# A change to a kernel

A Trainium2 kernel in raw Bass. Each change is traced through the code before it is run; then its result is given, and at the end why.

## The inputs

From the reference program:

~~~python
kernel_name = 'mk_adj_resnorm_d1_adj_r2_d5b27e'
_drawn_inputs = setup_inputs
def setup_inputs(seed: int=0):
    np.random.seed(seed)
    _w = jnp.asarray
    def _rec_inputs():
        import jax
        import jax.numpy as jnp
        _gk = jax.random.key(seed)
        x = -0.0001538 + 1 * jax.random.normal(jax.random.fold_in(_gk, 1), (128, 128, 384), jnp.float32)
        _a = jax.random.bernoulli(jax.random.fold_in(_gk, 2), 0.03125, (128, 128, 128))
        _a = jnp.logical_or(_a, jnp.eye(128, dtype=bool))
        adj = _a
        return (x, adj)
    x, adj = _rec_inputs()
    def _L0_gnn_setup():
        import jax, jax.numpy as jnp
        import numpy as np
        B, S, H = (4, 1024, 384)
        NUM_HEADS = 6
        HEAD_SIZE = H // NUM_HEADS
        NEG = -9000000000000000.0
        def _heads(x):
            b, s, _ = x.shape
            return x.reshape(b, s, NUM_HEADS, HEAD_SIZE).transpose(0, 2, 1, 3)
        key = jax.random.key(seed)
        ks = jax.random.split(key, 10)
        seq_inputs = jax.random.normal(ks[0], (B, S, H), dtype=jnp.float32)
        gm = jax.random.randint(ks[1], (B, S, S), 0, 2) > 0
        graph_mask = gm | jnp.eye(S, dtype=bool)[None]
        sc = 1.0 / np.sqrt(H)
        Wq = jax.random.normal(ks[2], (H, H), dtype=jnp.float32) * sc
        bq = jnp.zeros((H,), dtype=jnp.float32)
        Wk = jax.random.normal(ks[3], (H, H), dtype=jnp.float32) * sc
        bk = jnp.zeros((H,), dtype=jnp.float32)
        Wv = jax.random.normal(ks[4], (H, H), dtype=jnp.float32) * sc
        bv = jnp.zeros((H,), dtype=jnp.float32)
        Wf = jax.random.normal(ks[5], (H, H), dtype=jnp.float32) * sc
        bf = jnp.zeros((H,), dtype=jnp.float32)
        return {'seq_inputs': seq_inputs, 'Wq': Wq, 'bq': bq, 'Wk': Wk, 'bk': bk, 'Wv': Wv, 'bv': bv, 'Wf': Wf, 'bf': bf, 'graph_mask': graph_mask}
    _L0_gnn_all = _L0_gnn_setup()
    _L0_gnn_in = {k: v for k, v in _L0_gnn_all.items() if k in ('Wq', 'bq', 'Wk', 'bk', 'Wv', 'bv', 'Wf', 'bf')}
    del _L0_gnn_all
    return {'x': x, 'adj': adj, 'L0_gnn_Wq': _L0_gnn_in['Wq'], 'L0_gnn_bq': _L0_gnn_in['bq'], 'L0_gnn_Wk': _L0_gnn_in['Wk'], 'L0_gnn_bk': _L0_gnn_in['bk'], 'L0_gnn_Wv': _L0_gnn_in['Wv'], 'L0_gnn_bv': _L0_gnn_in['bv'], 'L0_gnn_Wf': _L0_gnn_in['Wf'], 'L0_gnn_bf': _L0_gnn_in['bf']}
def setup_inputs(seed=0):
    import zlib
    import numpy as np
    out = dict(_drawn_inputs(seed))
    spreads = {'L0_gnn_bq': (0.0, 0.1),
     'L0_gnn_bk': (0.0, 0.1),
     'L0_gnn_bv': (0.0, 0.1),
     'L0_gnn_bf': (0.0, 0.1)}
    factors = {}
    for name, (base, spread) in spreads.items():
        noise = np.random.default_rng([zlib.crc32(name.encode()), seed]).standard_normal(out[name].shape)
        drawn = base * np.exp(spread * noise) if base else spread * noise
        out[name] = jnp.asarray(drawn.astype(out[name].dtype))
    for name, factor in factors.items():
        out[name] = (out[name] * factor).astype(out[name].dtype)
    return out
~~~

## The kernel

This version passes the check below. Parts that the changes do not touch are left out, as marked.

~~~python
from contextlib import ExitStack
import concourse.bass as bass
from concourse import mybir
ALU = mybir.AluOpType
ACT = mybir.ActivationFunctionType
AX = mybir.AxisListType
F32 = mybir.dt.float32
F32R = mybir.dt.float32r
U8 = mybir.dt.uint8
P = 128
BATCH = 128
SEQ = 128
HID = 384
HEADS = 6
HEAD = HID // HEADS
KC = HID // P
MATS = HEADS // 2
GROUP = 4
GTOK = GROUP * SEQ
GROUPS = BATCH // GROUP
LAST = GROUPS - 1
TURN = 2
BANK = 512
BLK = 32
BLOCKS = SEQ // BLK
MASKED = -9000000000000000.0
LOWEST = -3.0e38
SCALE = 1.0 / HEAD ** 0.5
EPS = 1e-5
RING = TURN * GROUP
BY_MATMUL = TURN * GROUP
BY_VECTOR = tuple(range(BATCH - 5, BATCH))
TURNED_HERE = (BATCH - 2, BATCH - 1)
TURNS = GROUPS // TURN - 1
QK_JOBS = [("q", 0), ("k", 0), ("q", 1), ("k", 1), ("k", 2), ("q", 2)]
CTX_BANKS = (0, 3, 1, 4)
NJ = len(QK_JOBS)
HALF = NJ // 2
WARM_UPS = (10, 4)
DMA = 16
def real(g, count=GROUPS):
    return not isinstance(g, int) or 0 <= g < count
def past(eng, sem, n, per=1):
    value = (n + 1) * per
    if isinstance(value, int) and value <= 0:
        return
    eng.wait_ge(sem, value)
def run_steps(eng, step, first=0, turns=TURNS):
    for g in range(first, TURN):
        step(g // TURN, g % TURN)
    with eng.Fori(1, turns) as i:
        for c in range(TURN):
            step(i, c)
    for g in range(turns * TURN, LAST):
        step(g // TURN, g % TURN)
def attention_block(nc, x, adj, wq, bq, wk, bk, wv, bv, wf, bf, out):
    ctx = ExitStack()
    with ctx:
        def sb(name, shape, dt=F32):
            return ctx.enter_context(nc.sbuf_tensor(name, shape, dt))
        def sem(name):
            return ctx.enter_context(nc.semaphore(name))
# ... lines 63 to 67 left out
        xT_lo = sb("xT_lo", [P, TURN, KC, GTOK], F32R)
        w_hi = {m: sb(f"w{m}_hi", [P, KC, HID], F32R) for m in "qkvf"}
        w_lo = {m: sb(f"w{m}_lo", [P, KC, HID], F32R) for m in "qkvf"}
        qT = sb("qT", [P, TURN, MATS, GTOK])
        kT = sb("kT", [P, TURN, MATS, GTOK])
# ... lines 73 to 79 left out
        inv_sum = sb("inv_sum", [P, GROUP, HEADS])
        p_turned = sb("p_turned", [P, 2, BLOCKS, HEADS, BLK])
        pT = sb("pT", [P, GROUP, BLOCKS, HEADS, BLK])
        p_out = nc.dram_tensor("p_out", (RING, P, HEADS * SEQ), F32).ap()
        cT_hi = sb("cT_hi", [P, GROUP, KC, SEQ], F32R)
        cT_lo = sb("cT_lo", [P, GROUP, KC, SEQ], F32R)
        y_sb = sb("y_sb", [P, GROUP, HID])
        w_raw = {"q": y_sb[:, 0:KC, :]}
        for m, later in (("v", probs[:, 0:2, :, :].rearrange("p e h k -> p (e h k)")),
                         ("k", probs[:, 2:4, :, :].rearrange("p e h k -> p (e h k)")),
                         ("f", pT[:, :, :, :, :].rearrange("p n a h j -> p (n a h j)"))):
            w_raw[m] = later[:, 0:KC * HID].rearrange("p (c n) -> p c n", n=HID)
        stats = sb("stats", [P, GROUP, 6])
        mean_var = sb("mean_var", [P, 3 * GROUP, 2])
        var_eps = sb("var_eps", [P, 3 * GROUP, 1])
        rstd = sb("rstd", [P, 3 * GROUP, 1])
        minus_half = sb("minus_half", [P, 1])
        ident = sb("ident", [P, P])
        bq_col = sb("bq_col", [P, KC])
        bk_col = sb("bk_col", [P, KC])
        bv_col = sb("bv_col", [P, KC])
        ones = sb("ones", [P, P])
        bv_rows = sb("bv_rows", [P, KC, HID])
        bf_row = sb("bf_row", [P, HID])
        bias_row = sb("bias_row", [P, HID])
        def ps(name, banks):
            return ctx.enter_context(nc.psum_tensor(name, [P, banks * BANK], F32))
        scores_ps = ps("scores_ps", 6)
        work_ps = [ps("work_ps0", 1), ps("work_ps1", 1)]
        def apart(eng):
            eng.nop(nofuse=True)
        def score_cols(e, h):
            tile = e * MATS + h // 2
            first = (h % 2 * MATS + tile // 4) * BANK + tile % 4 * SEQ
            return slice(first, first + SEQ)
        def ctx_bank(e):
            bank = CTX_BANKS[e]
            return scores_ps[:, bank * BANK:(bank + 1) * BANK]
        bias_bank = scores_ps[:, 5 * BANK:5 * BANK + HID]
        def stats_slot(e, n):
            late = n // GROUP - LAST + 2 if isinstance(n, int) else 0
            return max(late, 0) * GROUP + e
        def y_slot(e, n):
            if isinstance(n, int) and n >= LAST * GROUP:
                return qT[:, 0, :, :].rearrange("p m t -> p (m t)")[:, e * HID:(e + 1) * HID]
            if isinstance(n, int) and n >= (LAST - 1) * GROUP:
                return xT[:, e, :, :].rearrange("p k s -> p (k s)")
            return y_sb[:, e, :]
        def turned_bank(e, half):
            return work_ps[half] if e == GROUP - 1 else scores_ps[:, (2 + half * MATS) * BANK:(3 + half * MATS) * BANK]
        def tokens(e):
            return slice(e * SEQ, (e + 1) * SEQ)
        def chunks(ap):
            return ap[:, 0:HID].rearrange("p (c s) -> p c s", c=KC)
        def by_matmul(n):
            return isinstance(n, int) and n < BY_MATMUL
        def xT_bank(e):
            return scores_ps[:, e * BANK:(e + 1) * BANK]
        def xT_source(e, n):
            return chunks(xT_bank(e)) if by_matmul(n) else xT[:, e, :, :]
        x_loaded = [sem(f"x_loaded{n}") for n in range(RING)]
        x_blocks_loaded = [sem(f"x_blocks_loaded{n}") for n in range(TURN)]
# ... lines 142 to 174 left out
        y_aggr = sem("y_aggr")
        var_ready = sem("var_ready")
        cT_hi_ready = sem("cT_hi_ready")
        xT_hi_ready = sem("xT_hi_ready")
        exp_done = sem("exp_done")
        v_copied = sem("v_copied")
        qk_copied = sem("qk_copied")
        masked_ready = sem("masked_ready")
        x_biased = sem("x_biased")
        probs_ready = sem("probs_ready")
        rstd_ready = sem("rstd_ready")
        y_ready = sem("y_ready")
        last_y_ready = sem("last_y_ready")
        def first_of(i, c):
            return (TURN * i + c) * GROUP
        def load_weight_rows(eng, m, w, k):
            eng.dma_start(w_raw[m][:, k, :], w[k * P:(k + 1) * P, :]).then_inc(w_part_loaded[m][k], DMA)
        def load_weight_part(eng, m, w, k):
            cols = slice(k * P, (k + 1) * P)
            eng.dma_start(w_raw[m][:, :, cols], w[:, cols].rearrange("(c p) n -> p c n", p=P)
                          ).then_inc(w_part_loaded[m][k], DMA)
        def part(m, k):
            return (slice(k, k + 1), slice(0, HID)) if m == "v" else (slice(0, KC), slice(k * P, (k + 1) * P))
        def load_bias_column(eng, dst, b, loaded):
            eng.dma_start(dst[:, :], b.rearrange("(c p) -> p c", p=P), allow_slow_non_contiguous=True
                          ).then_inc(loaded, DMA)
        block = ctx.enter_context(nc.Block())
        @block.sync
        def _(sp):
            def load_x(n, slot):
                past(sp, x_biased, n - RING)
                if isinstance(n, int):
                    past(sp, xT_done, min(n - RING, BY_MATMUL - 1))
                sp.dma_start(x_in[:, slot, :], x[bass.ds(n, 1), :, :].rearrange("b p d -> p (b d)")
                             ).then_inc(x_loaded[slot], DMA)
            def load_x_blocks(i, c, moves):
                g, slot = TURN * i + c, c % TURN
                if moves[0] == 0:
                    past(sp, x_turned, (g - 2) * GROUP + GROUP - 1 - BY_MATMUL)
                rows = x[bass.ds(g * GROUP, GROUP), :, :].rearrange("n (a j) d -> j (n a) d", j=BLK)
                for m in moves:
                    k, b = m // BLOCKS, m % BLOCKS
                    first = k * P + b * BLK
                    sp.dma_start(x_blocks[b * BLK:(b + 1) * BLK, slot, k, :, :],
                                 rows[:, :, first:first + BLK]).then_inc(x_blocks_loaded[slot], DMA)
            def load_adj(i, c):
                g, slot = TURN * i + c, c % TURN
                past(sp, masked_ready, (g - 2) * GROUP + GROUP - 1)
                sp.dma_start(adj_u8[:, slot, :, :],
                             adj[bass.ds(g * 2 * (GROUP // 2), GROUP), :, :].rearrange("b q k -> q b k")
                             ).then_inc(adj_loaded[slot], DMA)
            def store_blocks(c, e, n):
                past(sp, blocks_turned, n)
                sp.dma_start(p_out[c * GROUP + e], p_turned[:, e % 2, :, :, :].rearrange("p b h j -> p (b h j)")
                             ).then_inc(p_stored[e % 2], DMA)
            def load_blocks(i, c, e, n):
                past(sp, p_stored[e % 2], 2 * (TURN * i + c) + e // 2, per=DMA)
                past(sp, ctx_done, n - GROUP)
                for b in range(BLOCKS):
                    sp.dma_start(pT[b * BLK:(b + 1) * BLK, e, :, :, :].rearrange("i a h j -> i a (h j)"),
                                 p_out[c * GROUP + e].rearrange("(a i) (b f) -> b i a f", a=BLOCKS, b=BLOCKS)[b]
                                 ).then_inc(pT_landed[e], DMA)
            def store_y(e, n):
                if isinstance(n, int) and n in BY_VECTOR:
                    sp.wait_ge(last_y_ready, BY_VECTOR.index(n) + 1)
                else:
                    past(sp, y_ready, n)
                sp.dma_start(out[bass.ds(n, 1), :, :].rearrange("b p d -> p (b d)"), y_slot(e, n)
                             ).then_inc(y_stored[e], DMA)
            def step(i, c):
                g, n = TURN * i + c, first_of(i, c)
                if real(g + 3) and not by_matmul(n + 3 * GROUP):
                    load_x_blocks(i, c + 3, range(0, 4))
                if real(g - 2):
                    for e in (2, 3):
                        store_y(e, n - 2 * GROUP + e)
                if real(g + 2):
                    load_adj(i, c + 2)
                if real(g + 1) and not by_matmul(n + GROUP):
                    for e in range(GROUP):
                        load_x(n + GROUP + e, (c + 1) % TURN * GROUP + e)
                if real(g):
                    store_blocks(c, 0, n)
                if real(g + 3) and not by_matmul(n + 3 * GROUP):
                    load_x_blocks(i, c + 3, range(4, 8))
                if real(g):
                    load_blocks(i, c, 0, n)
                    store_blocks(c, 1, n + 1)
                if real(g + 3) and not by_matmul(n + 3 * GROUP):
                    load_x_blocks(i, c + 3, range(8, 12))
                if real(g):
# ... lines 266 to 270 left out
                    for e in (0, 1):
                        store_y(e, n - GROUP + e)
            def beginning():
                load_x(0, 0)
                load_weight_rows(sp, "v", wv, 1)
                for n in range(1, GROUP):
                    load_x(n, n)
                load_weight_part(sp, "k", wk, 0)
                load_bias_column(sp, bq_col, bq, qk_biases_loaded)
                load_bias_column(sp, bk_col, bk, qk_biases_loaded)
                load_weight_part(sp, "k", wk, 1)
                load_weight_part(sp, "q", wq, 2)
                for n in range(GROUP, BY_MATMUL):
                    load_x(n, n)
                load_bias_column(sp, bv_col, bv, vf_biases_loaded)
                sp.dma_start(bf_row[:, :], bf.rearrange("(a n) -> a n", a=1).broadcast_to([P, HID])
                             ).then_inc(vf_biases_loaded, DMA)
                sp.dma_start(w_raw["f"][:, :, :], wf.rearrange("(c p) n -> p c n", p=P)).then_inc(wf_loaded, DMA)
            def ending():
                n = LAST * GROUP
                store_y(2, n - 2 * GROUP + 2)
                for e in (0, 1):
                    store_blocks(LAST % TURN, e, n + e)
                    load_blocks(LAST // TURN, LAST % TURN, e, n + e)
                store_y(3, n - 2 * GROUP + 3)
                for e in range(GROUP):
                    store_y(e, n - GROUP + e)
                for e in range(GROUP):
                    store_y(e, n + e)
            beginning()
            run_steps(sp, step, -2, TURNS - 1)
            ending()
            for slot in range(GROUP):
                sp.wait_ge(y_stored[slot], DMA * GROUPS)
        @block.tensor
        def _(pe):
            def split_product(dst, pairs, done, n_chunks=KC):
                for k in range(n_chunks):
                    s_hi, s_lo, m_hi, m_lo = pairs(k)
                    nc.tensor.matmul(dst, s_hi, m_hi, start=k == 0, stop=False)
                    nc.tensor.matmul(dst, s_hi, m_lo, start=False, stop=False)
                    last = nc.tensor.matmul(dst, s_lo, m_hi, start=False, stop=k == n_chunks - 1)
                last.then_inc(done, 1)
            def scores(i, c):
                g, n = TURN * i + c, first_of(i, c)
                past(pe, qk_copied, g, per=NJ)
                past(pe, y_added, n - GROUP - 1)
                if isinstance(g, int) and g == 0:
                    pe.wait_ge(xT_split, BY_MATMUL)
                for e in range(GROUP):
                    if isinstance(g, int) and g == 0 and e == 2:
                        pe.wait_ge(bias_row_ready, 1)
                    for h in range(HEADS):
                        rows = slice(h % 2 * HEAD, (h % 2 + 1) * HEAD)
                        last = nc.tensor.matmul(scores_ps[:, score_cols(e, h)], qT[rows, c, h // 2, tokens(e)],
                                                kT[rows, c, h // 2, tokens(e)], start=True, stop=True)
                    last.then_inc(scores_done, 1)
            def ctx_product(i, c, e):
                g, n = TURN * i + c, first_of(i, c) + e
                past(pe, v_copied, n)
                if isinstance(n, int) and n in TURNED_HERE:
                    pe.wait_ge(pT_copied, 2 * (TURNED_HERE.index(n) + 1))
                else:
                    past(pe, pT_landed[e], g, per=BLOCKS * DMA)
                if isinstance(g, int) and g == LAST:
                    past(pe, y_added, n - GROUP)
                else:
                    past(pe, max_found, first_of(i, c) + GROUP + max(e, 1) - (e == 3))
                dst = ctx_bank(e)
                for h in range(HEADS):
                    half = h % 2 * HEAD
                    last = nc.tensor.matmul(dst[half:half + HEAD, h // 2 * SEQ:(h // 2 + 1) * SEQ],
                                            v_sb[:, c % TURN * GROUP + e, h * HEAD:(h + 1) * HEAD],
                                            pT[:, e, :, h, :], start=True, stop=True)
                last.then_inc(ctx_done, 1)
            def out_product(e, n):
                if isinstance(n, int) and n == 0:
                    pe.wait_ge(w_split["f"], KC)
                pe.wait_ge(cT_split, n + 1)
                split_product(ctx_bank(e)[:, 0:HID], lambda k: (
                    cT_hi[:, e, k, :], cT_lo[:, e, k, :], w_hi["f"][:, k, :], w_lo["f"][:, k, :]), out_done)
            def qk_product(i, c, j):
                mat, m = QK_JOBS[j]
                g, n = TURN * i + c, first_of(i, c)
                if isinstance(g, int) and g == 0:
                    pe.wait_ge(w_split[mat], m + 1)
                past(pe, xT_split, n + GROUP - 1)
                if j < 2:
                    past(pe, v_copied, max(n - GROUP, 0) + 2 + j if isinstance(n, int) else n - GROUP + 2 + j)
                else:
                    past(pe, qk_copied, g * NJ + j - 2)
                split_product(work_ps[j % 2][:, :], lambda k: (
                    w_hi[mat][:, k, m * P:(m + 1) * P], w_lo[mat][:, k, m * P:(m + 1) * P],
                    xT_hi[:, c % TURN, k, :], xT_lo[:, c % TURN, k, :]), qk_done)
            def v_operands(c, e):
                return lambda k: (xT_hi[:, c % TURN, k, tokens(e)], xT_lo[:, c % TURN, k, tokens(e)],
                                  w_hi["v"][:, k, :], w_lo["v"][:, k, :])
            def v_product(i, c, e):
                g, n = TURN * i + c, first_of(i, c) + e
                past(pe, xT_split, n)
                if e >= 2:
                    past(pe, v_copied, n - 2)
                elif not isinstance(g, int) or g > 0:
                    past(pe, qk_copied, g * NJ + NJ - 2 + e)
                split_product(work_ps[e % 2][:, 0:HID], v_operands(c, e), v_done)
            def first_v():
                pe.wait_ge(xT_split, 1)
                dst = work_ps[0][:, 0:HID]
                for k in range(KC):
                    x_hi, x_lo, v_hi, v_lo = v_operands(0, 0)(k)
                    pe.wait_ge(w_split["v"], k + 1)
                    nc.tensor.matmul(dst, x_hi, v_hi, start=k == 0, stop=False)
                    nc.tensor.matmul(dst, x_hi, v_lo, start=False, stop=False)
                    last = nc.tensor.matmul(dst, x_lo, v_hi, start=False, stop=k == KC - 1)
                last.then_inc(v_done, 1)
            def transpose_x(n):
                pe.wait_ge(x_loaded[n], DMA)
                past(pe, xT_split, n - GROUP)
                for k in range(KC):
                    last = nc.tensor.transpose(xT_bank(n % GROUP)[:, k * SEQ:(k + 1) * SEQ],
                                               x_in[:, n, k * P:(k + 1) * P], ident[:, :])
                last.then_inc(xT_done, 1)
            def transpose_p(e, n):
                pe.wait_ge(probs_ready, n + 1)
                if e == GROUP - 1:
                    pe.wait_ge(v_copied, n + 1)
                for h in range(HEADS):
                    last = nc.tensor.transpose(turned_bank(e, h // MATS)[:, h % MATS * SEQ:(h % MATS + 1) * SEQ],
                                               probs[:, e, h, :], ident[:, :])
                last.then_inc(pT_done, 1)
            def warm_up(n):
                for _ in range(n):
                    nc.tensor.transpose(work_ps[1][:, 0:P], ident[:, :], ident[:, :])
            def bias_product():
                pe.wait_ge(bv_scaled, KC)
                pe.wait_ge(ones_ready, 1)
                nc.tensor.matmul(bias_bank, ones[:, :], bv_rows[:, KC - 1, :], start=True, stop=True
                                 ).then_inc(bias_mm, 1)
            def step(i, c):
# ... lines 410 to 413 left out
                if real(g - 1):
                    for e in range(GROUP):
                        ctx_product(i, c - 1, e)
                for j in range(HALF, NJ):
                    qk_product(i, c + 1, j)
                if real(g - 1):
                    for e in range(GROUP):
                        out_product(e, n - GROUP + e)
                if real(g + 1, LAST):
                    for e in range(GROUP):
                        v_product(i, c + 1, e)
            def ending():
                i, c, n = LAST // TURN, LAST % TURN, LAST * GROUP
                v_product(i, c, 0)
                scores(i, c)
                v_product(i, c, 1)
                for e in (0, 1):
                    ctx_product(i, c - 1, e)
                v_product(i, c, 2)
                for e in (2, 3):
                    ctx_product(i, c - 1, e)
                v_product(i, c, 3)
                for e in range(3):
                    out_product(e, n - GROUP + e)
                transpose_p(2, n + 2)
                out_product(3, n - GROUP + 3)
                transpose_p(3, n + 3)
                for e in range(GROUP):
                    ctx_product(i, c, e)
                for e in range(GROUP):
                    out_product(e, n + e)
            def beginning():
                pe.wait_ge(ident_ready, 2)
                warm_up(WARM_UPS[0])
                transpose_x(0)
                warm_up(WARM_UPS[1])
                transpose_x(1)
                first_v()
                transpose_x(2)
                v_product(0, 0, 1)
                transpose_x(3)
                v_product(0, 0, 2)
                v_product(0, 0, 3)
                for j in range(NJ):
                    qk_product(0, 0, j)
                    if j in (1, 3):
                        transpose_x(GROUP + j - 1)
                        transpose_x(GROUP + j)
                bias_product()
            beginning()
            run_steps(pe, step)
            ending()
        @block.vector
        def _(dve):
            def split_weight(m, k):
                chunk, cols = part(m, k)
                dve.wait_ge(w_hi_ready[m], k + 1)
                nc.vector.tensor_tensor(w_lo[m][:, chunk, cols], w_raw[m][:, chunk, cols],
                                        w_hi[m][:, chunk, cols].bitcast(F32), ALU.subtract).then_inc(w_split[m], 1)
            def round_last_ctx(e):
                n = (LAST - 1) * GROUP + e
                dve.wait_ge(ctx_done, n + 1)
                past(dve, out_done, n - GROUP)
                nc.vector.tensor_copy(cT_hi[:, e, :, :], chunks(ctx_bank(e))).then_inc(cT_hi_ready, 1)
            def split_ctx(e, n):
                dve.wait_ge(cT_hi_ready, n + 1)
                nc.vector.tensor_tensor(cT_lo[:, e, :, :], chunks(ctx_bank(e)), cT_hi[:, e, :, :].bitcast(F32),
                                        ALU.subtract).then_inc(cT_split, 1)
            def turn_x(i, c, e):
                g, n, slot = TURN * i + c, first_of(i, c) + e, c % TURN
                past(dve, x_blocks_loaded[slot], i + c // TURN - 1, per=KC * BLOCKS * DMA)
                past(dve, xT_split, n - GROUP)
                nc.vector.transpose(xT[:, e, :, :].rearrange("p k (a j) -> p k a j", a=BLOCKS),
                                    x_blocks[:, slot, :, e * BLOCKS:(e + 1) * BLOCKS, :]).then_inc(x_turned, 1)
            def split_x(c, e, n):
                par, tok = c % TURN, tokens(e)
                past(dve, xT_hi_ready, n)
                nc.vector.tensor_tensor(xT_lo[:, par, :, tok], xT_source(e, n),
                                        xT_hi[:, par, :, tok].bitcast(F32), ALU.subtract).then_inc(xT_split, 1)
            def mask_and_max(e, n):
                past(dve, scores_done, n if e == GROUP - 1 else n + 1)
                past(dve, masked_ready, n)
                past(dve, blocks_turned, n - GROUP)
                apart(dve)
                for h in range(HEADS):
                    last = nc.vector.tensor_tensor_reduce(
                        out=probs[:, e, h, :], in0=scores_ps[:, score_cols(e, h)], in1=mask_bias[:, e, :],
                        scale=SCALE, scalar=LOWEST, op0=ALU.add, op1=ALU.max,
                        accum_out=row_max[:, e, h:h + 1])
                last.then_inc(max_found, 1)
                past(dve, max_found, n)
                nc.vector.tensor_scalar(neg_max[:, e, :], row_max[:, e, :], -1.0, None, ALU.mult
                                        ).then_inc(max_negated, 1)
            def turn_blocks(i, c, e, n):
                past(dve, probs_ready, n)
                past(dve, p_stored[e % 2], 2 * (TURN * i + c) + e // 2 - 1, per=DMA)
                nc.vector.transpose(p_turned[:, e % 2, :, :, :].rearrange("p b h j -> p h b j"),
                                    probs[:, e, :, :].rearrange("p h (b k) -> p h b k", b=BLOCKS)
                                    ).then_inc(blocks_turned, 1)
            def invert_sums(e, n):
                past(dve, exp_done, n)
                past(dve, probs_ready, n - GROUP)
                nc.vector.reciprocal(inv_sum[:, e, :], row_sum[:, e, :]).then_inc(sum_inverted, 1)
            def add_residual(i, c, e, n):
                past(dve, out_done, n)
                past(dve, x_biased, n)
                if not isinstance(n, int) or n < (LAST - 1) * GROUP:
                    past(dve, y_stored[e], TURN * i + c - 1, per=DMA)
                nc.vector.tensor_tensor(y_slot(e, n), ctx_bank(e)[:, 0:HID],
                                        x_bias[:, c % TURN * GROUP + e, :], ALU.add).then_inc(y_added, 1)
            def find_stats(e, n):
                at = stats_slot(e, n)
                past(dve, y_added, n)
                nc.vector.bn_stats(stats[:, e, :], y_slot(e, n)).then_inc(y_stats, 1)
                past(dve, y_stats, n)
                if at < GROUP:
                    past(dve, y_ready, n - GROUP)
                apart(dve)
                nc.vector.bn_aggr(mean_var[:, at, :], stats[:, e, :]).then_inc(y_aggr, 1)
                past(dve, y_aggr, n)
                nc.vector.tensor_scalar(var_eps[:, at, :], mean_var[:, at, 1:2], EPS, None, ALU.add
                                        ).then_inc(var_ready, 1)
            def normalise_last(e, n):
                at = stats_slot(e, n)
                dve.wait_ge(rstd_ready, n + 1)
                nc.vector.tensor_scalar(y_slot(e, n), y_slot(e, n), mean_var[:, at, 0:1], rstd[:, at, 0:1],
                                        ALU.subtract, ALU.mult).then_inc(last_y_ready, 1)
            def step(i, c):
                g, n = TURN * i + c, first_of(i, c)
# ... lines 543 to 579 left out
            def ending():
                i, c, n = LAST // TURN, LAST % TURN, LAST * GROUP
                for e in range(3):
                    mask_and_max(e, n + e)
                invert_sums(0, n)
                split_ctx(0, n - GROUP)
                mask_and_max(3, n + 3)
                turn_blocks(i, c, 0, n)
                split_ctx(1, n - GROUP + 1)
                invert_sums(1, n + 1)
                round_last_ctx(2)
                split_ctx(2, n - GROUP + 2)
                invert_sums(2, n + 2)
                round_last_ctx(3)
                split_ctx(3, n - GROUP + 3)
                turn_blocks(i, c, 1, n + 1)
                add_residual(i, c - 1, 0, n - GROUP)
                add_residual(i, c - 1, 1, n - GROUP + 1)
                invert_sums(3, n + 3)
                find_stats(0, n - GROUP)
                add_residual(i, c - 1, 2, n - GROUP + 2)
                find_stats(1, n - GROUP + 1)
                add_residual(i, c - 1, 3, n - GROUP + 3)
                find_stats(2, n - GROUP + 2)
                split_ctx(0, n)
                find_stats(3, n - GROUP + 3)
                for e in range(1, GROUP):
                    split_ctx(e, n + e)
                for e in range(GROUP):
                    add_residual(i, c, e, n + e)
                    find_stats(e, n + e)
                    if e > 1:
                        normalise_last(3, n - GROUP + 3) if e == 2 else normalise_last(0, n)
                for e in range(1, GROUP):
                    normalise_last(e, n + e)
            def beginning():
                split_weight("v", 0)
                split_x(0, 0, 0)
                split_weight("v", 1)
                split_weight("v", 2)
                for e in range(1, GROUP):
                    split_x(0, e, e)
                split_weight("q", 0)
                split_weight("k", 0)
                split_weight("q", 1)
                for k in range(1, KC):
                    split_weight("k", k)
                split_weight("q", 2)
                for e in (0, 1):
                    split_x(1, e, GROUP + e)
                dve.wait_ge(wf_loaded, DMA)
                dve.wait_ge(vf_biases_loaded, 2 * DMA)
                nc.vector.tensor_scalar(bv_rows[:, 0, :], w_raw["f"][:, 0, :], bv_col[:, 0:1], None, ALU.mult
                                        ).then_inc(bv_scaled, 1)
                for k in range(1, KC):
                    dve.wait_ge(bv_scaled, k)
                    nc.vector.scalar_tensor_tensor(bv_rows[:, k, :], w_raw["f"][:, k, :], bv_col[:, k:k + 1],
                                                   bv_rows[:, k - 1, :], ALU.mult, ALU.add).then_inc(bv_scaled, 1)
                for e in (2, 3):
                    split_x(1, e, GROUP + e)
                for k in range(KC):
                    split_weight("f", k)
                dve.wait_ge(bias_mm, 1)
                nc.vector.tensor_tensor(bias_row[:, :], bias_bank, bf_row[:, :], ALU.add
                                        ).then_inc(bias_row_ready, 1)
            beginning()
            run_steps(dve, step)
            ending()
        @block.scalar
        def _(act):
            load_weight_rows(act, "v", wv, 0)
            load_weight_rows(act, "v", wv, 2)
            def round_weight(m, k):
                act.wait_ge(w_part_loaded[m][k], DMA)
                cols = slice(k * P, (k + 1) * P)
                nc.scalar.copy(w_hi[m][:, :, cols], w_raw[m][:, :, cols]).then_inc(w_hi_ready[m], 1)
            def round_x(c, e, n):
                if by_matmul(n):
                    act.wait_ge(xT_done, n + 1)
                else:
                    past(act, x_turned, n - BY_MATMUL)
                    past(act, v_done, n - RING)
                nc.scalar.copy(xT_hi[:, c % TURN, :, tokens(e)], xT_source(e, n)).then_inc(xT_hi_ready, 1)
            def round_ctx(e, n):
                past(act, ctx_done, n)
                past(act, out_done, n - GROUP)
                nc.scalar.copy(cT_hi[:, e, :, :], chunks(ctx_bank(e))).then_inc(cT_hi_ready, 1)
            def exps(e, n, first=0, end=HEADS):
                if first == 0:
                    act.wait_ge(max_negated, n + 1)
                for h in range(first, end):
                    last = nc.scalar.activation(probs[:, e, h, :], probs[:, e, h, :], ACT.Exp,
                                                bias=neg_max[:, e, h:h + 1], scale=1.0,
                                                accum_out=row_sum[:, e, h:h + 1])
                if end == HEADS:
                    last.then_inc(exp_done, 1)
            def copy_v(c, e, n):
                past(act, v_done, n)
                past(act, ctx_done, n - RING)
                nc.scalar.copy(v_sb[:, c % TURN * GROUP + e, :], work_ps[e % 2][:, 0:HID]).then_inc(v_copied, 1)
            def copy_qk(i, c, j):
                mat, m = QK_JOBS[j]
                g = TURN * i + c
                past(act, qk_done, g * NJ + j)
                past(act, scores_done, (g - 2) * GROUP + GROUP - 1)
                dst, col = (qT, bq_col) if mat == "q" else (kT, bk_col)
                nc.scalar.activation(dst[:, c % TURN, m, :], work_ps[j % 2][:, :], ACT.Identity,
                                     bias=col[:, m:m + 1], scale=1.0).then_inc(qk_copied, 1)
            def step(i, c):
                g, n = TURN * i + c, first_of(i, c)
                exps(0, n, end=2)
                copy_qk(i, c + 1, 0)
                exps(0, n, first=2)
                copy_qk(i, c + 1, 1)
                exps(1, n + 1)
                copy_qk(i, c + 1, 2)
                if real(g - 1):
                    for e in (0, 1):
                        round_ctx(e, n - GROUP + e)
                exps(2, n + 2, end=2)
                copy_qk(i, c + 1, 3)
                exps(2, n + 2, first=2)
                copy_qk(i, c + 1, 4)
                if real(g - 1):
                    for e in (2, 3):
                        round_ctx(e, n - GROUP + e)
                exps(3, n + 3)
                copy_qk(i, c + 1, 5)
                if real(g + 2):
                    for e in range(GROUP):
                        round_x(c, e, n + 2 * GROUP + e)
                if real(g + 1, LAST):
                    for e in range(GROUP):
                        copy_v(c + 1, e, n + GROUP + e)
            def copy_pT(e, n):
                act.wait_ge(pT_done, TURNED_HERE.index(n) + 1)
                past(act, ctx_done, n - GROUP)
                for half in range(2):
                    nc.scalar.copy(pT[:, e, :, half * MATS:(half + 1) * MATS, :].rearrange("p a h j -> p h a j"),
                                   turned_bank(e, half)[:, 0:HID].rearrange("p (h a j) -> p h a j", h=MATS, a=BLOCKS)
                                   ).then_inc(pT_copied, 1)
            def ending():
                c, n = LAST % TURN, LAST * GROUP
                copy_v(c, 0, n)
                exps(0, n)
                copy_v(c, 1, n + 1)
                round_ctx(0, n - GROUP)
                exps(1, n + 1)
                round_ctx(1, n - GROUP + 1)
                exps(2, n + 2)
                copy_v(c, 2, n + 2)
                exps(3, n + 3)
                copy_v(c, 3, n + 3)
                for e in (2, 3):
                    copy_pT(e, n + e)
                for e in range(GROUP):
                    round_ctx(e, n + e)
            def beginning():
                round_x(0, 0, 0)
                load_weight_part(act, "q", wq, 0)
                load_weight_part(act, "q", wq, 1)
                load_weight_part(act, "k", wk, 2)
                round_x(0, 1, 1)
                round_x(0, 2, 2)
                copy_v(0, 0, 0)
                round_x(0, 3, 3)
                copy_v(0, 1, 1)
                round_weight("q", 0)
                round_weight("k", 0)
                round_weight("q", 1)
                round_weight("k", 1)
                copy_v(0, 2, 2)
                round_weight("k", 2)
                copy_v(0, 3, 3)
                round_weight("q", 2)
                act.wait_ge(qk_biases_loaded, 2 * DMA)
                for half in range(2):
                    copy_qk(0, 0, 2 * half)
                    copy_qk(0, 0, 2 * half + 1)
                    for e in (2 * half, 2 * half + 1):
                        round_x(1, e, GROUP + e)
                copy_qk(0, 0, 4)
                copy_qk(0, 0, 5)
            beginning()
            run_steps(act, step)
            ending()
        @block.gpsimd
        def _(pool):
            nc.gpsimd.memset(minus_half[:, :], -0.5).then_inc(half_ready, 1)
            nc.gpsimd.memset(ident[:, :], 0.0).then_inc(ident_ready, 1)
            pool.wait_ge(ident_ready, 1)
            nc.gpsimd.affine_select(out=ident[:, :], in_=ident[:, :], compare_op=ALU.not_equal, fill=1.0,
                                    base=0, pattern=[[-1, P]], channel_multiplier=1).then_inc(ident_ready, 1)
            nc.gpsimd.memset(ones[:, :], 1.0).then_inc(ones_ready, 1)
            for m in "vf":
                for k in range(KC):
                    chunk, cols = part(m, k)
                    if m == "v":
                        pool.wait_ge(w_part_loaded["v"][k], DMA)
                    else:
                        pool.wait_ge(wf_loaded, DMA)
                    nc.gpsimd.tensor_copy(w_hi[m][:, chunk, cols], w_raw[m][:, chunk, cols]
                                          ).then_inc(w_hi_ready[m], 1)
            pool.wait_ge(half_ready, 1)
            def make_mask_bias(i, c, e):
                g, n, par = TURN * i + c, first_of(i, c) + e, c % TURN
                past(pool, adj_loaded[par], i + c // TURN, per=DMA)
                past(pool, max_found, n - GROUP)
                apart(pool)
                nc.gpsimd.tensor_scalar(mask_bias[:, e, :], adj_u8[:, par, e, :], -MASKED / SCALE,
                                        MASKED / SCALE, ALU.mult, ALU.add).then_inc(masked_ready, 1)
            def add_bias(i, c, e, n):
                slot = c * GROUP + e
                past(pool, x_loaded[slot], i, per=DMA)
                past(pool, y_added, n - RING)
                nc.gpsimd.tensor_tensor(x_bias[:, slot, :], x_in[:, slot, :], bias_row[:, :], ALU.add
                                        ).then_inc(x_biased, 1)
            def normalise_y(e, n):
                at = stats_slot(e, n)
                pool.wait_ge(var_ready, n + 1)
                nc.gpsimd.tensor_tensor(rstd[:, at, :], var_eps[:, at, :], minus_half[:, :], ALU.pow
                                        ).then_inc(rstd_ready, 1)
                if isinstance(n, int) and n in BY_VECTOR:
                    return
                pool.wait_ge(rstd_ready, n + 1)
                apart(pool)
                nc.gpsimd.tensor_scalar(y_slot(e, n), y_slot(e, n), mean_var[:, at, 0:1], rstd[:, at, 0:1],
                                        ALU.subtract, ALU.mult).then_inc(y_ready, 1)
            def normalise_probs(e, n):
                pool.wait_ge(sum_inverted, n + 1)
                nc.gpsimd.tensor_tensor(probs[:, e, :, :], probs[:, e, :, :],
                                        inv_sum[:, e, :].unsqueeze(2).broadcast_to([P, HEADS, SEQ]), ALU.mult
                                        ).then_inc(probs_ready, 1)
            def step(i, c):
                g, n = TURN * i + c, first_of(i, c)
                if real(g - 2):
                    for e in (2, 3):
                        normalise_y(e, n - 2 * GROUP + e)
                for e in range(3):
# ... lines 819 to 831 left out
            def beginning():
                for e in range(GROUP):
                    make_mask_bias(0, 0, e)
                pool.wait_ge(bias_row_ready, 1)
            def ending():
                i, c, n = LAST // TURN, LAST % TURN, LAST * GROUP
                normalise_y(2, n - 2 * GROUP + 2)
                normalise_probs(0, n)
                for e in (0, 1):
                    add_bias(i, c, e, n + e)
                for e in range(1, GROUP):
                    normalise_probs(e, n + e)
                for e in (2, 3):
                    add_bias(i, c, e, n + e)
                normalise_y(3, n - 2 * GROUP + 3)
                for e in range(GROUP):
                    normalise_y(e, n - GROUP + e)
                for e in range(GROUP):
                    normalise_y(e, n + e)
# ... lines 851 to 853 left out
_INS = ["x", "adj", "L0_gnn_Wq", "L0_gnn_bq", "L0_gnn_Wk", "L0_gnn_bk", "L0_gnn_Wv", "L0_gnn_bv",
        "L0_gnn_Wf", "L0_gnn_bf"]
def kernel(**inputs):
# ... lines 857 to 862 left out
    for name in _INS:
        a = _np.ascontiguousarray(inputs[name])
        arrays[f"in_{name}"] = a
        args.append(nc.dram_tensor(f"in_{name}", a.shape, _mybir.dt.from_np(a.dtype), kind="ExternalInput").ap())
    out = nc.dram_tensor("out_0", (BATCH, SEQ, HID), F32, kind="ExternalOutput").ap()
# ... lines 868 to 871 left out
~~~

## The check

Each version is built for the chip and then run in the instruction-level simulator with its race detector on. The run must end, and the outputs must be finite and agree with the reference within bounds. A version can fail by a data race, a semaphore race, a deadlock, NaN or inf, wrong values, a read of memory that it has not written, or a refusal by the build. The simulator fills memory that was never written with NaN and refuses most reads of bytes that still belong to an earlier tile.

## Change 1, to the kernel above

~~~diff
--- before.py
+++ after.py
@@ -28,8 +28,8 @@
 SCALE = 1.0 / HEAD ** 0.5
 EPS = 1e-5
 RING = TURN * GROUP
-BY_MATMUL = TURN * GROUP
-BY_VECTOR = tuple(range(BATCH - 5, BATCH))
+BY_MATMUL = GROUP
+BY_SCALAR = tuple(range(BATCH - 8, BATCH - 1))
 TURNED_HERE = (BATCH - 2, BATCH - 1)
 TURNS = GROUPS // TURN - 1
 QK_JOBS = [("q", 0), ("k", 0), ("q", 1), ("k", 1), ("k", 2), ("q", 2)]
@@ -93,6 +93,7 @@
         mean_var = sb("mean_var", [P, 3 * GROUP, 2])
         var_eps = sb("var_eps", [P, 3 * GROUP, 1])
         rstd = sb("rstd", [P, 3 * GROUP, 1])
+        scaled_mean = sb("scaled_mean", [P, 3 * GROUP, 1])
         minus_half = sb("minus_half", [P, 1])
         ident = sb("ident", [P, P])
         bq_col = sb("bq_col", [P, KC])
@@ -184,6 +185,8 @@
         probs_ready = sem("probs_ready")
         rstd_ready = sem("rstd_ready")
         y_ready = sem("y_ready")
+        mean_scaled = sem("mean_scaled")
+        scalar_y_ready = sem("scalar_y_ready")
         last_y_ready = sem("last_y_ready")
         def first_of(i, c):
             return (TURN * i + c) * GROUP
@@ -235,8 +238,10 @@
                                  p_out[c * GROUP + e].rearrange("(a i) (b f) -> b i a f", a=BLOCKS, b=BLOCKS)[b]
                                  ).then_inc(pT_landed[e], DMA)
             def store_y(e, n):
-                if isinstance(n, int) and n in BY_VECTOR:
-                    sp.wait_ge(last_y_ready, BY_VECTOR.index(n) + 1)
+                if isinstance(n, int) and n in BY_SCALAR:
+                    sp.wait_ge(scalar_y_ready, BY_SCALAR.index(n) + 1)
+                elif isinstance(n, int) and n == BATCH - 1:
+                    sp.wait_ge(last_y_ready, 1)
                 else:
                     past(sp, y_ready, n)
                 sp.dma_start(out[bass.ds(n, 1), :, :].rearrange("b p d -> p (b d)"), y_slot(e, n)
@@ -280,8 +285,6 @@
                 load_bias_column(sp, bk_col, bk, qk_biases_loaded)
                 load_weight_part(sp, "k", wk, 1)
                 load_weight_part(sp, "q", wq, 2)
-                for n in range(GROUP, BY_MATMUL):
-                    load_x(n, n)
                 load_bias_column(sp, bv_col, bv, vf_biases_loaded)
                 sp.dma_start(bf_row[:, :], bf.rearrange("(a n) -> a n", a=1).broadcast_to([P, HID])
                              ).then_inc(vf_biases_loaded, DMA)
@@ -426,11 +429,9 @@
                 i, c, n = LAST // TURN, LAST % TURN, LAST * GROUP
                 v_product(i, c, 0)
                 scores(i, c)
-                v_product(i, c, 1)
-                for e in (0, 1):
-                    ctx_product(i, c - 1, e)
-                v_product(i, c, 2)
-                for e in (2, 3):
+                for e in (1, 2):
+                    v_product(i, c, e)
+                for e in range(GROUP):
                     ctx_product(i, c - 1, e)
                 v_product(i, c, 3)
                 for e in range(3):
@@ -456,9 +457,6 @@
                 v_product(0, 0, 3)
                 for j in range(NJ):
                     qk_product(0, 0, j)
-                    if j in (1, 3):
-                        transpose_x(GROUP + j - 1)
-                        transpose_x(GROUP + j)
                 bias_product()
             beginning()
             run_steps(pe, step)
@@ -481,7 +479,7 @@
                                         ALU.subtract).then_inc(cT_split, 1)
             def turn_x(i, c, e):
                 g, n, slot = TURN * i + c, first_of(i, c) + e, c % TURN
-                past(dve, x_blocks_loaded[slot], i + c // TURN - 1, per=KC * BLOCKS * DMA)
+                past(dve, x_blocks_loaded[slot], i + c // TURN - 1 + c % TURN, per=KC * BLOCKS * DMA)
                 past(dve, xT_split, n - GROUP)
                 nc.vector.transpose(xT[:, e, :, :].rearrange("p k (a j) -> p k a j", a=BLOCKS),
                                     x_blocks[:, slot, :, e * BLOCKS:(e + 1) * BLOCKS, :]).then_inc(x_turned, 1)
@@ -608,10 +606,7 @@
                 for e in range(GROUP):
                     add_residual(i, c, e, n + e)
                     find_stats(e, n + e)
-                    if e > 1:
-                        normalise_last(3, n - GROUP + 3) if e == 2 else normalise_last(0, n)
-                for e in range(1, GROUP):
-                    normalise_last(e, n + e)
+                normalise_last(3, n + 3)
             def beginning():
                 split_weight("v", 0)
                 split_x(0, 0, 0)
@@ -625,8 +620,6 @@
                 for k in range(1, KC):
                     split_weight("k", k)
                 split_weight("q", 2)
-                for e in (0, 1):
-                    split_x(1, e, GROUP + e)
                 dve.wait_ge(wf_loaded, DMA)
                 dve.wait_ge(vf_biases_loaded, 2 * DMA)
                 nc.vector.tensor_scalar(bv_rows[:, 0, :], w_raw["f"][:, 0, :], bv_col[:, 0:1], None, ALU.mult
@@ -635,10 +628,12 @@
                     dve.wait_ge(bv_scaled, k)
                     nc.vector.scalar_tensor_tensor(bv_rows[:, k, :], w_raw["f"][:, k, :], bv_col[:, k:k + 1],
                                                    bv_rows[:, k - 1, :], ALU.mult, ALU.add).then_inc(bv_scaled, 1)
-                for e in (2, 3):
-                    split_x(1, e, GROUP + e)
                 for k in range(KC):
                     split_weight("f", k)
+                for e in range(GROUP):
+                    turn_x(0, 1, e)
+                for e in range(GROUP):
+                    split_x(1, e, GROUP + e)
                 dve.wait_ge(bias_mm, 1)
                 nc.vector.tensor_tensor(bias_row[:, :], bias_bank, bf_row[:, :], ALU.add
                                         ).then_inc(bias_row_ready, 1)
@@ -711,6 +706,11 @@
                 if real(g + 1, LAST):
                     for e in range(GROUP):
                         copy_v(c + 1, e, n + GROUP + e)
+            def normalise_late(e, n):
+                at = stats_slot(e, n)
+                act.wait_ge(mean_scaled, BY_SCALAR.index(n) + 1)
+                nc.scalar.activation(y_slot(e, n), y_slot(e, n), ACT.Identity, bias=scaled_mean[:, at, :],
+                                     scale=rstd[:, at, :]).then_inc(scalar_y_ready, 1)
             def copy_pT(e, n):
                 act.wait_ge(pT_done, TURNED_HERE.index(n) + 1)
                 past(act, ctx_done, n - GROUP)
@@ -734,6 +734,8 @@
                     copy_pT(e, n + e)
                 for e in range(GROUP):
                     round_ctx(e, n + e)
+                for m in BY_SCALAR:
+                    normalise_late(m % GROUP, m)
             def beginning():
                 round_x(0, 0, 0)
                 load_weight_part(act, "q", wq, 0)
@@ -747,19 +749,16 @@
                 round_weight("q", 0)
                 round_weight("k", 0)
                 round_weight("q", 1)
+                copy_v(0, 2, 2)
                 round_weight("k", 1)
-                copy_v(0, 2, 2)
                 round_weight("k", 2)
                 copy_v(0, 3, 3)
                 round_weight("q", 2)
                 act.wait_ge(qk_biases_loaded, 2 * DMA)
-                for half in range(2):
-                    copy_qk(0, 0, 2 * half)
-                    copy_qk(0, 0, 2 * half + 1)
-                    for e in (2 * half, 2 * half + 1):
-                        round_x(1, e, GROUP + e)
-                copy_qk(0, 0, 4)
-                copy_qk(0, 0, 5)
+                for j in range(NJ):
+                    copy_qk(0, 0, j)
+                    if j < GROUP:
+                        round_x(1, j, GROUP + j)
             beginning()
             run_steps(act, step)
             ending()
@@ -799,10 +798,14 @@
                 pool.wait_ge(var_ready, n + 1)
                 nc.gpsimd.tensor_tensor(rstd[:, at, :], var_eps[:, at, :], minus_half[:, :], ALU.pow
                                         ).then_inc(rstd_ready, 1)
-                if isinstance(n, int) and n in BY_VECTOR:
+                if isinstance(n, int) and n == BATCH - 1:
                     return
                 pool.wait_ge(rstd_ready, n + 1)
                 apart(pool)
+                if isinstance(n, int) and n in BY_SCALAR:
+                    nc.gpsimd.tensor_scalar(scaled_mean[:, at, :], mean_var[:, at, 0:1], rstd[:, at, 0:1], -1.0,
+                                            ALU.mult, ALU.mult).then_inc(mean_scaled, 1)
+                    return
                 nc.gpsimd.tensor_scalar(y_slot(e, n), y_slot(e, n), mean_var[:, at, 0:1], rstd[:, at, 0:1],
                                         ALU.subtract, ALU.mult).then_inc(y_ready, 1)
             def normalise_probs(e, n):
~~~

### Trace

1. The hunks in order.
 - Constants: `BY_MATMUL` goes from 8 to 4, and `BY_VECTOR` (123..127) becomes `BY_SCALAR` (120..126).
 - New SBUF tensor `scaled_mean` [P,12,1], 48 bytes per partition.
 - New semaphores `mean_scaled` and `scalar_y_ready`.
 - `store_y`: 120..126 wait on `scalar_y_ready`, 127 on `last_y_ready`.
 - SP `beginning`: loads of x 4..7 removed.
 - PE `ending`: `v_product` 2 moves ahead of context products 0 and 1.
 - PE `beginning`: transposes of x 4..7 (score banks 0..3) removed.
 - `turn_x`: wait index gains `c % TURN`.
 - DVE `ending`: `normalise_last` kept only for 127.
 - DVE `beginning`: `turn_x(0, 1, e)` added, and `split_x` of 4..7 moved after the f weights.
 - ACT: `normalise_late` added at the end; `copy_v(0, 2, 2)` and `round_x` 4..7 reordered.
 - Pool `normalise_y`: 120..126 produce `scaled_mean`, and 127 returns after `rstd`.

2. Does anything still bring x 4..7 into `x_blocks`? SP starts at g=-2, so i=-1, c=0, n=-8. The guard is `not by_matmul(n + 3 * GROUP)`, which asks about 4, and 4<4 is false. `load_x_blocks(-1, 3, ...)` has g=1 and slot 1, reading x[4:8]. The wait index is (1-2)*4+3-4=-5, so `past` returns. The three calls with moves 0..3, 4..7 and 8..11 stand outside `if real(g)`, so 12 DMAs raise `x_blocks_loaded[1]` to 192. At g=-1 group 2 goes to slot 0 with index -1, value 0, no wait. Every group from 1 on has a source.

3. Slot reuse. At g=0 group 3 goes to slot 1 and waits `x_turned` at index (3-2)*4+3-4=3, value 4. The first four increments are batches 4..7 in DVE `beginning`. At g=1 group 4 waits for 8, the end of group 2. For a middle group 17 the wait is (15*4+3-4)+1=60, and batch 63 is increment 60. The last, group 31, waits for 116, and batch 119 is increment 116. No block is overwritten before it is turned.

4. `turn_x` counts. `turn_x(0, 1, e)` gives 0+0-1+1=0, so it waits for 192, the first load of slot 1. The calls in `step` are left out. For the operands (0,2) the index is 0, wait 192, group 2 first in slot 0. For (0,3) it is 0+1-1+1=1, wait 384, group 3 second in slot 1. The formula matches any such group, because slot 1 has received (g+1)/2 loads. The next load of a slot waits for its turns, so a partial count of a later load cannot meet this wait. A DMA's full count means its data landed, as the Trainium skill states on its DMA page.

5. `x_in` still needs 4..7 for the residual. SP at g=0 has n+GROUP=4, not by matmul, so `load_x(4+e, 4+e)` runs, with the first load of each slot needing no wait. At g=1, load 8 waits `x_biased` 1 and `xT_done` min(0,3)+1=1; load 11 waits `xT_done` 4, exactly the four transposes left. Inside `Fori` n starts at 12 and is symbolic; its slot's former tenant is 4 or later, never transposed, so the missing `xT_done` wait is harmless there. `add_bias` waits 16 per turn per slot, and each slot still gets one load per turn.

6. Rounding and splitting 4..7. `xT_source(e, 4)` now selects `xT[:, e]`. The writer is `turn_x`; `round_x` waits `x_turned` n-4+1, that is 1..4. `past(act, v_done, n - RING)` is negative, and `xT_hi` half 1 has no earlier user. `split_x(1, e, 4+e)` waits `xT_hi_ready` 5..8. Group 2's `turn_x` waits `xT_split` n-4, so `xT` is free again. The score banks now hold only x 0..3; `pe.wait_ge(xT_split, BY_MATMUL)` waits 4, and each split waits for its ACT copy, so both readers have finished.

7. Is there a cycle at the start? ACT stops at `round_x(1, 0, 4)` until DVE turns batch 4. DVE gets there after q/k splits (ACT's rounds precede), `wf_loaded` (SP issues it without waits), and f splits (Pool rounds). `turn_x` needs SP's g=-2 loads, whose adjacent `load_adj` index is negative. ACT's four rounds need `qk_done` 1..4; PE's jobs need q/k splits and `qk_copied` j-2, which ACT has issued by then. DVE then waits `bias_mm`, placed after job 5, which needs copy 3. Every arrow points back; the chain ends. The early `copy_v(0, 2, 2)` needs only `v_done` 3, which depends on x splits and earlier copies, not on k weights.

8. PE `ending`. `v_product(i, c, 2)` waits `v_copied` 125, counting batch 124, ACT's first item in `ending`, so `work_ps0` is free. Then context products of group 30 wait `max_found` 126, 126, 127, 127. DVE does `mask_and_max` of 124..126 before its first `split_ctx`, so these are reached. `v_product(i, c, 3)` waits batch 125's copy, issued before ACT's `round_ctx`. No dependence on a later context product arises.

9. `scaled_mean`: who writes it first? Pool, for n=120..126 with `at` 4..10, all inside 12 slots. `normalise_y` waits `var_ready` n+1, which follows `bn_aggr` through `y_aggr`, then waits its own `rstd_ready`. The value is mean*rstd*-1, with one pointer scalar and one immediate, fp32 SBUF operands; group 30 and 31 slots differ, so nothing is reused.

10. ACT `normalise_late` computes y*rstd + (-mean*rstd). The Trainium skill's ScalarE page gives `func(scale * in + bias)` with [128,1] pointers allowed for both. `scaled_mean[:, at, :]` and `rstd[:, at, :]` are [P,1]. `mean_scaled` index+1 covers Pool's write and its awaited `rstd`. The y bytes come from DVE: `y_added`, then `bn_stats` awaited by `y_stats`, then `var_ready`, then Pool. So the in-place write also follows the statistics read. `y_slot` is `xT[:, e]` for group 30 and 384 columns of `qT[:, 0]` for group 31, 4*384=1536=3*512.

11. Stores and counts. `y_ready` is now raised for 0..119 only; `store_y(3, ...)` of 119 waits 120. Group 30 has `at`>=4, so `find_stats` does not ask for more. SP stores 120..126 at `scalar_y_ready` 1..7, in ACT's order, and 127 at `last_y_ready` 1, raised once by `normalise_last(3, n + 3)` after `rstd_ready` 128. These stores stand after the last `store_blocks`/`load_blocks`, so waiting for late ACT work cannot block `pT`. Each `y_stored` still reaches 32*16.

12. Removed `normalise_last` calls took `rstd_ready` waits with them. Are those needed by the DVE neighbours? `add_residual` writes `y_slot` of group 31, and `find_stats` uses slots 8..11, neither dependent on `rstd`. `stats[:, e]` of group 30 was read by a `bn_aggr` already awaited through `y_aggr`. Nothing else leaned on them.

13. Weighing. The left-out `step` lines are not decided here. The riskiest new access is `turn_x(0, 1, e)` reading `x_blocks` slot 1; the line with `i + c // TURN - 1 + c % TURN` makes it wait for the whole first load. For the tail, `act.wait_ge(mean_scaled, ...)` closes the ACT write. No printed line yields a fault, so the forecast is a pass, with small doubt left for unseen declarations and step bodies.

Verdict before the run: it passes the check (chance of passing: 88 in 100).

### Result

The version passed the check.

## Why change 1 passed

A near version deadlocked:

~~~text
DeadlockException: Deadlock detected!
simulate(): machine quiescent with 5 timeline(s) still parked — deadlock:
  The program has branches, so an instruction said to be still to come may never run.
  Core 0: SP is stuck at I-792 (DMACopy, kernel.py:247): scalar_y_ready (Sem178) is 0 and must be >= 1. Nothing found on this core adds to it.
  Core 0: PL is stuck at I-4293 (EventSemaphore, just after kernel.py:795): barrier_Pool_Activation_PE_DVE_SP_gather (Sem96) is 3 and must be >= 4. SP I-4290 (Drain) would add 1, but comes 11 instructions after I-792, where SP is stuck.
[cut]
~~~

From that version to this one:

~~~diff
--- before.py
+++ after.py
@@ -607,8 +607,5 @@
                     add_residual(i, c, e, n + e)
                     find_stats(e, n + e)
-                    if e > 1:
-                        normalise_last(3, n - GROUP + 3) if e == 2 else normalise_last(0, n)
-                for e in range(1, GROUP):
-                    normalise_last(e, n + e)
+                normalise_last(3, n + 3)
             def beginning():
                 split_weight("v", 0)
@@ -710,4 +707,9 @@
                     for e in range(GROUP):
                         copy_v(c + 1, e, n + GROUP + e)
+            def normalise_late(e, n):
+                at = stats_slot(e, n)
+                act.wait_ge(mean_scaled, BY_SCALAR.index(n) + 1)
+                nc.scalar.activation(y_slot(e, n), y_slot(e, n), ACT.Identity, bias=scaled_mean[:, at, :],
+                                     scale=rstd[:, at, :]).then_inc(scalar_y_ready, 1)
             def copy_pT(e, n):
                 act.wait_ge(pT_done, TURNED_HERE.index(n) + 1)
@@ -733,4 +735,6 @@
                 for e in range(GROUP):
                     round_ctx(e, n + e)
+                for m in BY_SCALAR:
+                    normalise_late(m % GROUP, m)
             def beginning():
                 round_x(0, 0, 0)
@@ -800,6 +804,6 @@
                 apart(pool)
                 if isinstance(n, int) and n in BY_SCALAR:
-                    nc.gpsimd.tensor_tensor(scaled_mean[:, at, :], mean_var[:, at, 0:1], rstd[:, at, :], ALU.mult
-                                            ).then_inc(mean_scaled, 1)
+                    nc.gpsimd.tensor_scalar(scaled_mean[:, at, :], mean_var[:, at, 0:1], rstd[:, at, 0:1], -1.0,
+                                            ALU.mult, ALU.mult).then_inc(mean_scaled, 1)
                     return
                 nc.gpsimd.tensor_scalar(y_slot(e, n), y_slot(e, n), mean_var[:, at, 0:1], rstd[:, at, 0:1],
~~~

The riskiest place is the new late path. `store_y` holds batches 120 to 126 on `scalar_y_ready`, a semaphore the kernel did not have before, so some instruction must raise it seven times.

In the passing version `normalise_late` ends in `.then_inc(scalar_y_ready, 1)`, and ACT's `ending` calls it through `for m in BY_SCALAR:`, once for each of the seven batches, in store order. SP's waits of 1 to 7 are therefore all met. Each call first waits on `mean_scaled`, which Pool raises after its own `rstd_ready` wait, so bias and scale are written before ACT reads them.

The near version had neither the function nor the loop. Its message says SP is stuck at I-792 because `scalar_y_ready` is 0 and must be >= 1, and "Nothing found on this core adds to it". The wait value 1 belongs to batch 120, index 0 of `BY_SCALAR`. Pool's I-4293 is only a follower: its barrier lacks the increment that SP I-4290 would give after I-792.

The rule comes from the code and the message: a wait needs a producer that is actually issued. The new start path also holds: `turn_x(0, 1, e)` waits 0+0-1+1=0, hence 192, which is the twelve x 4..7 DMAs at 16 each.

On a chip. No chip run of this version is shown, and a pass in the simulator leaves that open.

The trace in hindsight. Step 11 decided it, with step 10: the seven `scalar_y_ready` waits are matched by seven ACT increments, and 127 by the one `last_y_ready`. The counts were recounted: 192 and 384 in step 4, 60 and 116 in step 3, 126 and 127 in step 8, slots 4 to 10 in step 9, and 120 in step 11. Step 4 assumed operands for the `turn_x` calls in the left-out `step` lines and said they were left out; step 13 left those bodies open. In the simulator the pass settles that doubt, and the unseen declarations. Step 13 named `turn_x` as the riskiest access, while the near version failed at the tail increment.

To carry over. When a change moves the last outputs to another engine behind a new semaphore, check that the producing function is both defined and called there, once for each value the stores wait for.
